# A change to a kernel

A Trainium2 kernel in raw Bass. Each change is traced through the code before it is run; then its result is given, and at the end why.

## The inputs

From the reference program:

~~~python
kernel_name = 'mk_gnn_resnorm_d1_gnn_r8_c74cbb'
_drawn_inputs = setup_inputs
def setup_inputs(seed: int=0):
    np.random.seed(seed)
    _w = jnp.asarray
    def _rec_inputs():
        import jax
        import jax.numpy as jnp
        _gk = jax.random.key(seed)
        x = -0.0003713 + 1 * jax.random.normal(jax.random.fold_in(_gk, 1), (6250, 256), jnp.float32)
        src = jax.random.randint(jax.random.fold_in(_gk, 2), (100000,), 0, 6250, jnp.int32)
        dst = jnp.minimum((6250 * jax.random.uniform(jax.random.fold_in(_gk, 3), (100000,)) ** 2.0).astype(jnp.int32), 49999)
        _o = jnp.argsort(dst, stable=True)
        src = src[_o]
        dst = dst[_o]
        edge_attr_64 = 0.000189758 + 1.00013 * jax.random.normal(jax.random.fold_in(_gk, 12), (100000, 64), jnp.float32)
        return (x, src, dst, edge_attr_64)
    x, src, dst, edge_attr_64 = _rec_inputs()
    def _L0_gnn_setup():
        import jax, jax.numpy as jnp
        import numpy as np
        N_NODES = 6250
        N_EDGES = 100000
        NODE_IN = 256
        EDGE_OUT = 64
        GLOBAL_IN = 128
        NODE_OUT = 256
        HIDDEN = 512
        N_GRAPHS = 64
        key = jax.random.key(seed)
        ks = jax.random.split(key, 8)
        x = jax.random.normal(ks[0], (N_NODES, NODE_IN), dtype=jnp.float32)
        edge_index = jax.random.randint(ks[1], (2, N_EDGES), 0, N_NODES, dtype=jnp.int64)
        edge_attr = jax.random.normal(ks[2], (N_EDGES, EDGE_OUT), dtype=jnp.float32)
        u = jax.random.normal(ks[3], (N_GRAPHS, GLOBAL_IN), dtype=jnp.float32)
        batch = jnp.sort(jax.random.randint(ks[4], (N_NODES,), 0, N_GRAPHS, dtype=jnp.int64))
        in_dim = NODE_IN + EDGE_OUT + GLOBAL_IN
        b1s = 1.0 / np.sqrt(in_dim)
        b2s = 1.0 / np.sqrt(HIDDEN)
        W1 = jax.random.uniform(ks[5], (in_dim, HIDDEN), dtype=jnp.float32, minval=-b1s, maxval=b1s)
        b1 = jnp.zeros((HIDDEN,), dtype=jnp.float32)
        W2 = jax.random.uniform(ks[6], (HIDDEN, NODE_OUT), dtype=jnp.float32, minval=-b2s, maxval=b2s)
        b2 = jnp.zeros((NODE_OUT,), dtype=jnp.float32)
        return {'x': x, 'edge_index': edge_index, 'edge_attr': edge_attr, 'u': u, 'batch': batch, 'W1': W1, 'b1': b1, 'W2': W2, 'b2': b2}
    _L0_gnn_all = _L0_gnn_setup()
    _L0_gnn_in = {k: v for k, v in _L0_gnn_all.items() if k in ('u', 'W1', 'b1', 'W2', 'b2')}
    del _L0_gnn_all
    return {'x': x, 'src': src, 'dst': dst, 'edge_attr_64': edge_attr_64, 'L0_gnn_u': _L0_gnn_in['u'], 'L0_gnn_W1': _L0_gnn_in['W1'], 'L0_gnn_b1': _L0_gnn_in['b1'], 'L0_gnn_W2': _L0_gnn_in['W2'], 'L0_gnn_b2': _L0_gnn_in['b2']}
def setup_inputs(seed=0):
    import zlib
    import numpy as np
    out = dict(_drawn_inputs(seed))
    spreads = {'L0_gnn_b1': (0.0, 0.1), 'L0_gnn_b2': (0.0, 0.1)}
    factors = {}
    for name, (base, spread) in spreads.items():
        noise = np.random.default_rng([zlib.crc32(name.encode()), seed]).standard_normal(out[name].shape)
        drawn = base * np.exp(spread * noise) if base else spread * noise
        out[name] = jnp.asarray(drawn.astype(out[name].dtype))
    for name, factor in factors.items():
        out[name] = (out[name] * factor).astype(out[name].dtype)
    return out
~~~

## The kernel

This version passes the check below. Parts that the changes do not touch are left out, as marked.

~~~python
from contextlib import ExitStack
import concourse.bass as bass
from concourse import mybir
F32 = mybir.dt.float32
F32R = mybir.dt.float32r
BF16 = mybir.dt.bfloat16
I16 = mybir.dt.int16
I32 = mybir.dt.int32
U32 = mybir.dt.uint32
U16 = mybir.dt.uint16
U8 = mybir.dt.uint8
ALU = mybir.AluOpType
ACT = mybir.ActivationFunctionType
AX = mybir.AxisListType
P = 128
NODES, DIM = 6250, 256
EDGES, FEAT = 100000, 64
HID = 512
EPS = 1e-5
NP = 125
COLS = NODES // NP
BUCKETS = COLS // 2
ROW = FEAT + 1
XPART = 112
KX = DIM // P
KH = HID // P
FULL = EDGES // P
PART_ROWS = EDGES - FULL * P
BT = 3
CB = 6
CT = BT * CB
CHUNKS = -(-(FULL + 1) // CT)
TILES = CHUNKS * CT
BATCHES = CHUNKS * CB
HALF_T = CT // 2
HALF_C = CHUNKS // 2
GROUP = 4
SLOTS = GROUP
assert (BT * P + BUCKETS * (GROUP - 1)) // GROUP <= P
MOST_GROUPS = (BT * P + BUCKETS * (GROUP - 1)) // GROUP
PLANE = FEAT + 2
PART = 3 * PLANE
NODE, ONE = FEAT, PLANE + FEAT
GROW = SLOTS * PART
SUPERS = (-(-(FULL + 1) // BT) * MOST_GROUPS + BUCKETS * (P - 1)) // P
SUPER_PAIRS = -(-SUPERS // 2)
ZERO_SUPER = 2 * SUPER_PAIRS
TRASH = (ZERO_SUPER + 2) * P
TRASH_SLOTS = CB
ZTRASH = TRASH + TRASH_SLOTS * P
CLEARS = BUCKETS + 1
SORT_ROWS = ZTRASH + CLEARS * P
SUPER_COLS = -(-SUPERS // P)
PLACES = (SLOTS - 1) * MOST_GROUPS + P
OWN = 1024
assert MOST_GROUPS * GROUP < OWN
E1 = BUCKETS + 1
PAD = 16
SOON = 24
MAGIC = 12582912.0
FAR = 1.0e6
FAR_ROW = 65000.0
BIN = BUCKETS * CT
BANK_COLS = 512 // ROW
PAIR_BANKS = -(-BUCKETS // BANK_COLS)
BANKS = 2 * PAIR_BANKS
PSUM_BUFS = 3
PAIR_BUFS = 8
HOT_BUFS = 4
BODY = 2 * PAIR_BUFS
SUP_TURNS = SUPER_PAIRS // PAIR_BUFS
ACT_SLOT = SLOTS - 1
TURN = 3
TURNS = CHUNKS // TURN
assert CHUNKS == TURNS * TURN + 2
X_FIRST = 3
X_LAST = COLS - CHUNKS - X_FIRST
LOOK = (BATCHES - SOON) // 2
X_PIECES = 10
X_PIECE = COLS * DIM // X_PIECES
X_PARTS = 5
X_PART = X_PIECES // X_PARTS
B2_AHEAD = 3
assert X_PIECES < SUP_TURNS
STEPS = COLS // 2
PAIR = 10
PAIRS = STEPS // PAIR
NW = 2 * NP
def build(nc, x, src, attr, u, w1, b1, w2, b2, out):
    sorted_rows = nc.dram_tensor("sorted_rows", [SORT_ROWS, GROW], BF16, kind="Internal").ap()
    first_d = nc.dram_tensor("first_d", [BATCHES, E1], U8, kind="Internal").ap()
    jump_d = nc.dram_tensor("jump_d", [BATCHES, E1], U16, kind="Internal").ap()
    where_d = nc.dram_tensor("where_d", [2, SUPER_COLS * P], I32, kind="Internal").ap()
# ... lines 94 to 99 left out
    with ctx:
        def sb(name, shape, dt=F32):
            return ctx.enter_context(nc.sbuf_tensor(name, shape, dt))
        def edge_sb(name, shape, dt=F32):
            return edge_ctx.enter_context(nc.sbuf_tensor(name, shape, dt))
        def pb(name, shape, dt=F32):
            return ctx.enter_context(nc.psum_tensor(name, shape, dt))
        def sem(name):
            return ctx.enter_context(nc.semaphore(name))
        ident = sb("ident", [P, P])
        b2_all = sb("b2_all", [P, DIM])
        eps_col = sb("eps_col", [P, 1])
        where_row = sb("where_row", [1, 2 * SUPER_COLS * P], I32)
        node_of = sb("node_of", [P, 2 * P], I16)
        pre = sb("pre", [P, COLS * HID // P * NP])
        stats = sb("stats", [P, 2, 2, 6])
        mv = sb("mv", [P, 2, 2, 2])
        std = sb("std", [P, 2, 2])
        rstd = sb("rstd", [P, 2, 2])
        shift = sb("shift", [P, 2, 2])
        rcount = sb("rcount", [P, COLS])
        zeros = sb("zeros", [P, P], BF16)
        w1x = edge_sb("w1x", [P, KX, HID])
        xt = edge_sb("xt", [P, KX, NP])
        u_col = edge_sb("u_col", [P, 1])
# ... lines 125 to 155 left out
        scan = [edge_sb(f"scan{a}", [P, CB, PAD + E1]) for a in range(2)]
        first_b = edge_sb("first_b", [P, CB, E1], BF16)
        first_u = edge_sb("first_u", [P, CB, E1], U8)
        total = edge_sb("total", [P, BUCKETS])
        supers = edge_sb("supers", [P, BUCKETS])
        sscan = [edge_sb(f"sscan{a}", [P, PAD + E1]) for a in range(2)]
        row_of = edge_sb("row_of", [P, CB, 1 + E1])
        jump = edge_sb("jump", [P, CB, E1], U16)
        zrow = edge_sb("zrow", [P, CLEARS])
        zlimit = edge_sb("zlimit", [P, BUCKETS])
        passed = edge_sb("passed", [P, SUPER_COLS, BUCKETS])
        bucket_at = edge_sb("bucket_at", [P, SUPER_COLS])
        bank_at = edge_sb("bank_at", [P, SUPER_COLS])
        column = edge_sb("column", [P, SUPER_COLS])
        beyond = edge_sb("beyond", [P, SUPER_COLS])
        where = edge_sb("where", [P, 2, SUPER_COLS], I32)
        edge_ctx.close()
        H_AT = (COLS * KH * NP * 4 - CHUNKS * BIN * 2) // 4
        in_bucket = pre[:, H_AT:COLS * KH * NP].bitcast(BF16)
        def scratch(at, n):
            return perm_all[:, at * TILES:at * TILES + n]
        src_i = scratch(0, TILES).bitcast(I32)
        src_f = scratch(1, TILES)
        work = scratch(2, TILES)
        node_p = scratch(3, TILES)
        node_c = scratch(4, TILES)
        bucket = payload_all[:, 0:TILES // 2].bitcast(BF16)
        assert 5 * TILES <= CB * BT * PLACES // 2 and TILES <= CB * GROW
        EARLY = X_FIRST * KH * NP
        def early(at, n):
            return pre[:, EARLY + at:EARLY + at + n]
        w1u = early(0, HID)
        x_first = early(HID, X_FIRST * DIM)
        chosen = early(HID + X_FIRST * DIM, LOOK * E1)
        jumps_at = HID + X_FIRST * DIM + LOOK * E1
        jumps = early(jumps_at, BATCHES * E1 // 2).bitcast(U16)
        first_at = jumps_at + BATCHES * E1 // 2
        first = early(first_at, BATCHES * E1 // 4).bitcast(U8)
        assert EARLY + first_at + BATCHES * E1 // 4 <= H_AT
        assert MOST_GROUPS < 256 and SORT_ROWS < FAR_ROW < 65536
        xs = sb("xs", [P, COLS * DIM])
        z_both = sb("z", [P, 2 * 2 * DIM])
        z = [z_both[:, b * 2 * DIM:(b + 1) * 2 * DIM] for b in range(2)]
        w2_raw = z_both[:, :]
        w2r = [sb(f"w2_{part}", [P, KH * DIM], F32R) for part in ("high", "low")]
        w1er = [sb(f"w1e_{part}", [rows, HID], F32R) for part, rows in (("high", P), ("low", FEAT))]
        w1e_raw = sb("w1e_raw", [P, HID])[:, :]
        h_ctx = ExitStack()
        sup_pair = [h_ctx.enter_context(nc.sbuf_tensor(f"sup{k}", [P, 2, SLOTS, PART], BF16)) for k in range(PAIR_BUFS)]
        sup = [sup_pair[k // 2][:, k % 2, :, :] for k in range(BODY)]
        onehot = [h_ctx.enter_context(nc.sbuf_tensor(f"onehot{k}", [P, SLOTS, 2 * P], BF16)) for k in range(HOT_BUFS)]
        apart = [h_ctx.enter_context(nc.sbuf_tensor(f"apart{k}", [P, 2 * P], BF16)) for k in range(2)]
        h_ctx.close()
        means = sb("means", [P, COLS * FEAT])
        mean_parts = [sb(f"mean_parts{b}", [P, 2, 2, FEAT], F32R) for b in range(2)]
        aggt = [sb(f"aggt{b}", [P, NW], F32R) for b in range(2)]
        h_r = [[sb(f"h{b}_{part}", [P, KH * NW], F32R) for part in ("high", "low")] for b in range(2)]
        place_in = [sup[k][:, :, NODE:NODE + 2].bitcast(F32) for k in range(BODY)]
        ps = pb("ps", [P, 8 * 512])
        def bank(k, n=512, at=0):
            return ps[:, k * 512 + at:k * 512 + at + n]
        count_p = bank(0, BIN)
        before_p = bank(1, CB * BUCKETS).rearrange("p (s b) -> p s b", s=CB)
        total_p = bank(2, BUCKETS)
        slot_p = [[bank(2 * a + r // 2, PART, r % 2 * 256) for r in range(SLOTS)] for a in range(PSUM_BUFS)]
        slots_p = [ps[:, 2 * a * 512:2 * a * 512 + SLOTS * 256].rearrange("p (r w) -> p r w", w=256)[:, :, 0:PART]
                   for a in range(PSUM_BUFS)]
        xt_p = bank(6, KX * NP)
        rank_p = bank(6, BIN)
        bias_p = bank(5, KH)
        pre_p = bank(7, KH * NP)
        table_p = [bank(k, min(BANK_COLS, BUCKETS - k // 2 * BANK_COLS) * ROW) for k in range(BANKS)]
        h_p = [ps[:, 2 * b * 512:(2 * b + 2) * 512] for b in range(2)]
        y_p = [bank(4 + b) for b in range(2)]
        aggt_p = [bank(6 + b, NW) for b in range(2)]
        s_fill = sem("s_fill")
        s_const = sem("s_const")
        s_clear = sem("s_clear")
        s_src = sem("s_src")
        s_node = sem("s_node")
        s_bucket = sem("s_bucket")
        s_count = sem("s_count")
        s_group = sem("s_group")
        s_prefix = sem("s_prefix")
        s_place = sem("s_place")
        s_place_out = sem("s_place_out")
        s_place_in = [sem(f"s_place_in{k}") for k in range(2)]
        s_first_x = sem("s_first_x")
        s_pick = sem("s_pick")
        s_idx = sem("s_idx")
        s_supers = sem("s_supers")
# ... lines 247 to 293 left out
        s_h_lo = sem("s_h_lo")
        s_w_hi = sem("s_w_hi")
        s_w_lo = sem("s_w_lo")
        s_y = sem("s_y")
        s_z = sem("s_z")
# ... lines 299 to 305 left out
        PSUM_FREE = PSUM_BUFS
        PERM_FREE = CB
        CONSTS = 18 + SLOTS
        SUP_FREE = BODY
        block = ctx.enter_context(nc.Block())
        @block.sync
        def _(sp):
# ... lines 313 to 317 left out
            def load_attr(a, c):
                sp.dma_start(attr_buf[a][:, 0, :, 0:FEAT],
                             attr_main[:, bass.ds(c * (CT * FEAT), CT * FEAT)].rearrange("p (t f) -> p t f", f=FEAT)
                             ).then_inc(s_attr[a], 16)
            def load_x(a, c):
                for lo, hi in ((0, XPART), (XPART, NP)):
                    sp.dma_start(x_stage[a][lo:hi, :], x_v[lo:hi, bass.ds(c * DIM + X_FIRST * DIM, DIM)]
                                 ).then_inc(s_x[a], 16)
            sp.dma_start(w1x[:, :, :], w1[0:DIM, :].rearrange("(k p) n -> p k n", p=P)).then_inc(s_first_x, 16)
            for lo, hi in ((0, XPART), (XPART, NP)):
                sp.dma_start(x_first[lo:hi, :], x_v[lo:hi, 0:X_FIRST * DIM]).then_inc(s_first_x, 16)
            sp.dma_start(w1u, w1[DIM + FEAT:DIM + FEAT + P, :]).then_inc(s_w, 16)
            with nc.allow_non_contiguous_dma(reason="a vector down the partitions"):
                sp.dma_start(u_col[:, :], u[0, :].rearrange("(p o) -> p o", o=1)).then_inc(s_w, 16)
# ... lines 332 to 349 left out
            jump_row = jump_d.rearrange("j b -> (j b)")
            for k, (lo, hi) in enumerate(((0, SOON * E1), (SOON * E1, BATCHES * E1))):
                sp.dma_start(first[:, lo:hi], first_row[lo:hi].partition_broadcast(P)).then_inc(s_place_in[k], 16)
                sp.dma_start(jumps[:, lo:hi], jump_row[lo:hi].partition_broadcast(P)).then_inc(s_place_in[k], 16)
            def turn(m):
                for a in range(TURN):
                    sp.wait_ge(s_sorted, m * (TURN * CB) + (a * CB - (TURN - 1) * CB + PERM_FREE))
                    load_attr(a, m * TURN + a)
                    sp.wait_ge(s_xt_p, m * TURN + (a - TURN + 1 + X_FIRST))
                    load_x(a, m * TURN + a)
# ... lines 360 to 373 left out
            full = FULL - (CHUNKS - 1) * CT
            sp.dma_start(attr_buf[1][:, 0, 0:full, 0:FEAT],
                         attr_main[:, (CHUNKS - 1) * CT * FEAT:FULL * FEAT].rearrange("p (t f) -> p t f", f=FEAT)
                         ).then_inc(s_attr[1], 16)
            sp.dma_start(attr_buf[1][0:PART_ROWS, 0, full, 0:FEAT], attr[FULL * P:EDGES, :]).then_inc(s_attr[1], 16)
            for c in range(TURNS * TURN, CHUNKS + X_LAST):
                sp.wait_ge(s_xt_p, c - TURN + 1 + X_FIRST)
# ... lines 381 to 388 left out
            def super_turn(m, count=PAIR_BUFS):
                sp.load(row_regs[0:count], where_row[0:1, bass.ds(m * PAIR_BUFS + SUPER_COLS * P, count)])
                for k in range(count):
                    at = sp.snap(row_regs[k], min_val=0, max_val=ZERO_SUPER * P)
                    sp.wait_ge(s_added, m * BODY + (2 * k + 2))
                    sp.dma_start(sup_pair[k][:, :, :, :].rearrange("p s r w -> p s (r w)"),
                                 sorted_rows[bass.ds(at, 2 * P), :].rearrange("(s p) w -> p s w", p=P)
                                 ).then_inc(s_sup[k], 16)
            super_turn(0)
            for half in range(2):
                sp.dma_start(w1e_raw[half * FEAT:(half + 1) * FEAT, :], w1[DIM:DIM + FEAT, :]).then_inc(s_w2, 16)
            sp.dma_start(w2_raw.rearrange("p (k n) -> p k n", n=DIM), w2.rearrange("(k p) n -> p k n", p=P)
                         ).then_inc(s_w2, 16)
            for k in range(X_PARTS):
# ... lines 403 to 410 left out
            def store_step(g, b):
                sp.wait_ge(s_out, g * 2 + 2)
                for lo, hi in ((0, XPART), (XPART, NP)):
                    sp.dma_start(out_v[lo:hi, bass.ds(g * (2 * DIM), 2 * DIM)],
                                 z[b][lo:hi, :]).then_inc(s_store[b], 16)
# ... lines 416 to 418 left out
            sp.wait_ge(s_store[1], 32 * (STEPS // 2 + 1))
        @block.gpsimd
        def _(pool):
            nc.gpsimd.memset(src_i[:, FULL:TILES], 0).then_inc(s_fill, 1)
            nc.gpsimd.memset(ones[:, :], 1.0).then_inc(s_const, 1)
            nc.gpsimd.memset(tri[:, :], 1.0).then_inc(s_const, 1)
            nc.gpsimd.memset(tri_strict[:, :], 1.0).then_inc(s_const, 1)
            nc.gpsimd.memset(ident[:, :], 0.0).then_inc(s_const, 1)
            pool.wait_ge(s_const, 4)
            nc.gpsimd.affine_select(out=tri[:, :], in_=tri[:, :], compare_op=ALU.is_ge, fill=0.0,
                                    base=0, pattern=[[1, P]], channel_multiplier=-1).then_inc(s_const, 1)
            nc.gpsimd.affine_select(out=tri_strict[:, :], in_=tri_strict[:, :], compare_op=ALU.is_ge, fill=0.0,
                                    base=-1, pattern=[[1, P]], channel_multiplier=-1).then_inc(s_const, 1)
            nc.gpsimd.affine_select(out=ident[:, :], in_=ident[:, :], compare_op=ALU.not_equal, fill=1.0,
                                    base=0, pattern=[[-1, P]], channel_multiplier=1).then_inc(s_const, 1)
            nc.gpsimd.memset(one_chunk[:, :], 0.0).then_inc(s_const, 1)
            pool.wait_ge(s_const, 8)
            nc.gpsimd.affine_select(out=tri[:, :], in_=tri[:, :], compare_op=ALU.not_equal, fill=-float(OWN),
                                    base=0, pattern=[[-1, P]], channel_multiplier=1).then_inc(s_const, 1)
            nc.gpsimd.memset(one_chunk[:, CHUNKS - 1:CHUNKS], 1.0).then_inc(s_const, 1)
            nc.gpsimd.memset(group_size[:, :], 0.0).then_inc(s_const, 1)
            nc.gpsimd.memset(zeros[:, :], 0.0).then_inc(s_const, 1)
            nc.gpsimd.memset(eps_col[:, :], EPS).then_inc(s_const, 1)
            nc.gpsimd.iota(lane_i[:, :], pattern=[[0, 1]], base=0, channel_multiplier=1).then_inc(s_const, 1)
            nc.gpsimd.iota(trash_i[:, :].rearrange("p (a s) -> p a s", s=TRASH_SLOTS),
                           pattern=[[0, BATCHES // TRASH_SLOTS], [P, TRASH_SLOTS]], base=TRASH,
                           channel_multiplier=1).then_inc(s_const, 1)
            nc.gpsimd.iota(ztrash_i[:, :], pattern=[[P, CLEARS]], base=ZTRASH, channel_multiplier=1).then_inc(s_const, 1)
            nc.gpsimd.iota(super_i[:, :], pattern=[[P, SUPER_COLS]], base=0, channel_multiplier=1).then_inc(s_const, 1)
            for r in range(SLOTS):
                at, end = r * MOST_GROUPS, (r + 1) * MOST_GROUPS if r < SLOTS - 1 else PLACES
                nc.gpsimd.iota(place_of[:, at:end], pattern=[[GROUP, end - at]], base=r - OWN,
                               channel_multiplier=0).then_inc(s_const, 1)
            nc.gpsimd.iota(node_of[:, :], pattern=[[1, 2 * P]], base=1, channel_multiplier=0).then_inc(s_const, 1)
            nc.gpsimd.memset(zero_rows[:, :], 0.0).then_inc(s_clear, 1)
            pool.wait_ge(s_const, CONSTS)
            nc.gpsimd.affine_select(out=group_size[:, :], in_=group_size[:, :], compare_op=ALU.not_equal, fill=float(GROUP),
                                    base=0, pattern=[[-1, P]], channel_multiplier=1).then_inc(s_clear, 1)
            for a in range(TURN):
                nc.gpsimd.memset(attr_buf[a][:, :, :, FEAT:PLANE], 0.0).then_inc(s_clear, 1)
            pool.wait_ge(s_clear, 2 + TURN)
            for a in range(TURN):
                nc.gpsimd.memset(attr_buf[a][:, 1, :, FEAT:FEAT + 1], 1.0).then_inc(s_clear, 1)
            zeroed = 0
            for n in range(BATCHES):
                s = n % CB
                if n == 0:
                    pool.wait_ge(s_idx, 1)
                if n == SOON:
                    pool.wait_ge(s_idx, 2)
                if n == SOON + LOOK:
                    pool.wait_ge(s_idx, 3)
                pool.wait_ge(s_pay, n + 1 + PSUM_FREE)
                pool.indirect_dma_start(
                    out=sorted_rows, out_offset=bass.IndirectOffsetOnAxis(ap=idx[:, n:n + 1], axis=0),
                    in_=payload[s][:, :], in_offset=None).then_inc(s_sent[s], 16)
                if n >= 2 * SOON and n % CB == 0 and zeroed < CLEARS:
                    if zeroed == 0:
                        pool.wait_ge(s_idx, 5)
                    pool.indirect_dma_start(
                        out=sorted_rows, out_offset=bass.IndirectOffsetOnAxis(ap=zidx[:, zeroed:zeroed + 1], axis=0),
                        in_=zero_rows[:, :], in_offset=None).then_inc(s_zero_tail, 16)
                    zeroed += 1
            assert zeroed == CLEARS
            pool.wait_ge(s_w2, 3 * 16)
            for high, whole in ((w1er[0], w1e_raw), (w2r[0], w2_raw)):
                nc.gpsimd.tensor_copy(high[:, :], whole).then_inc(s_w_hi, 1)
            for n, (low, whole, high) in enumerate(((w1er[1], w1e_raw[0:FEAT, :], w1er[0][0:FEAT, :]),
                                                    (w2r[1], w2_raw, w2r[0][:, :]))):
                pool.wait_ge(s_w_hi, n + 1)
                nc.gpsimd.tensor_tensor(low[:, :], whole, high.bitcast(F32), ALU.subtract).then_inc(s_w_lo, 1)
            pool.wait_ge(s_b2, 16)
            for k in range(X_PARTS):
                pool.wait_ge(s_xs[k], 2 * 16 * X_PART)
            def add_b2(g):
                for c in range(2 * g, 2 * g + 2):
                    column_x = xs[0:NP, c * DIM:(c + 1) * DIM]
                    nc.gpsimd.tensor_tensor(column_x, column_x, b2_all[0:NP, :], ALU.add).then_inc(s_xb, 1)
            for g in range(B2_AHEAD):
                add_b2(g)
            def low_hidden(g, b):
                for c in range(2):
                    at, end = c * KH * NP, (c + 1) * KH * NP
                    pool.wait_ge(s_relu, g * 2 + c + 1)
                    nc.gpsimd.tensor_tensor(h_r[b][1][:, at:end], pre[:, g * KH * NW + at:g * KH * NW + end],
                                            h_r[b][0][:, at:end].bitcast(F32), ALU.subtract).then_inc(s_h_lo, 1)
            pool.sem_inc(s_h_lo, 4)
            for g in range(STEPS):
                low_hidden(g, g % 2)
                if g + B2_AHEAD < STEPS:
                    add_b2(g + B2_AHEAD)
        @block.scalar
        def _(act):
            act.sem_inc(s_pay, PSUM_FREE)
            def node_column(a, c):
                nc.scalar.copy(attr_buf[a][:, 0, :, NODE + 1:NODE + 2], node_at[:, bass.ds(c * CT, CT)].unsqueeze(2)
                               ).then_inc(s_aux, 1)
            def evacuate(c, s, first=False):
                if not first:
                    act.wait_ge(s_sent[s], c * 16)
                act.wait_ge(s_sorted, c * CB + (s + 1 + PERM_FREE))
                nc.scalar.copy(payload[s][:, :].rearrange("p (r w) -> p r w", w=PART), slots_p[s % PSUM_BUFS]).then_inc(s_pay, 1)
            def save_xt(d):
                act.wait_ge(s_xt_p, d + 1)
                act.wait_ge(s_pre_p, d + 1)
                nc.scalar.copy(xt[:, :, :], xt_p.rearrange("p (k n) -> p k n", n=NP)).then_inc(s_xt, 1)
            def save_pre(d):
                act.wait_ge(s_pre_p, d + 2)
                act.sem_inc(s_own_act, 1)
                for k in range(KH):
                    last = nc.scalar.activation(pre[:, bass.ds(d * (KH * NP) + k * NP, NP)], pre_p[:, k * NP:(k + 1) * NP],
                                                ACT.Identity, bias=hid_bias[:, k:k + 1])
                last.then_inc(s_pre, 1)
            def chunk(c, a, first=False, x_before=True, ahead=True):
                for s in range(CB):
                    evacuate(c, s, first)
                    if s == 0 and x_before:
                        save_pre(c + (X_FIRST - 1))
                    if s == 1 and ahead:
                        node_column((a + 1) % TURN, c + 1)
                    if s == CB - 3:
                        save_xt(c + X_FIRST)
# ... lines 541 to 564 left out
            def super_turn(m, count=BODY):
                for k in range(0, count, 2):
                    act.wait_ge(s_sup[k // 2], m * 16 + 16)
                    act.wait_ge(s_added, m * BODY + (k + 1 + SUP_FREE - HOT_BUFS))
                    nc.scalar.activation(apart[k // 2 % 2][:, :], node_of[:, :], ACT.Abs, scale=-1.0,
                                         bias=place_in[k][:, ACT_SLOT, :]).then_inc(s_apart, 1)
                    act.wait_ge(s_apart, m * PAIR_BUFS + (k // 2 + 1))
                    nc.scalar.activation(onehot[k % HOT_BUFS][:, ACT_SLOT, :], apart[k // 2 % 2][:, :], ACT.Relu, scale=-1.0,
                                         bias=1.0).then_inc(s_hot_a, 1)
# ... lines 574 to 576 left out
            def save_aggt(g, b):
                act.wait_ge(s_aggt_p, g + (1 + PAIR))
                act.wait_ge(s_h_p, g + 1)
                nc.scalar.copy(aggt[b][:, :], aggt_p[b]).then_inc(s_aggt, 1)
            def relu(g, b):
                act.wait_ge(s_hsum, g * 2 + (2 + 4))
                act.wait_ge(s_y, g + 1)
                act.sem_inc(s_own_act, 1)
                nc.scalar.activation(h_r[b][0][:, :], pre[:, bass.ds(g * (KH * NW), KH * NW)], ACT.Relu).then_inc(s_h, 1)
                act.wait_ge(s_h, g + 1)
                act.sem_inc(s_own_act, 1)
                for c in range(2):
                    half = pre[:, bass.ds(g * (KH * NW) + c * (KH * NP), KH * NP)]
                    nc.scalar.activation(half, half, ACT.Relu).then_inc(s_relu, 1)
            def deviation(g, b):
                act.wait_ge(s_mv, g * 2 + 2)
                nc.scalar.activation(std[0:NP, b, :], mv[0:NP, b, :, 1], ACT.Sqrt,
                                     bias=eps_col[0:NP, :]).then_inc(s_std, 1)
            def normalize(g, b):
                act.wait_ge(s_shift, g + 1)
                for c in range(2):
                    nc.scalar.activation(z[b][0:NP, c * DIM:(c + 1) * DIM], z[b][0:NP, c * DIM:(c + 1) * DIM],
                                         ACT.Identity, scale=rstd[0:NP, b, c:c + 1],
                                         bias=shift[0:NP, b, c:c + 1]).then_inc(s_out, 1)
            def step(g, b, left=STEPS):
                deviation(g, b)
                if left > 3:
                    save_aggt(g + 3, 1 - b)
                if left > 2:
                    relu(g + 2, b)
                normalize(g, b)
# ... lines 608 to 615 left out
            for g in range(PAIRS * PAIR, STEPS):
                step(g, g % 2, STEPS - g)
        @block.tensor
        def _(pe):
            pe.sem_inc(s_sorted, PERM_FREE)
            pe.wait_ge(s_const, CONSTS)
            pe.sem_inc(s_pre, 1)
            def transpose_x(d, x_rows):
                for k in range(KX):
                    last = nc.tensor.transpose(xt_p[:, k * NP:(k + 1) * NP], x_rows[:, k * P:(k + 1) * P],
                                               ident[0:NP, 0:NP])
                last.then_inc(s_xt_p, 1)
            def first_layer_x(d):
                pe.wait_ge(s_xt, d + 1)
                pe.wait_ge(s_pre, d + 1)
                for k in range(KH):
                    for c in range(KX):
                        last = nc.tensor.matmul(pre_p[:, k * NP:(k + 1) * NP], w1x[:, c, k * P:(k + 1) * P],
                                                xt[:, c, :], start=(c == 0), stop=(c == KX - 1))
                last.then_inc(s_pre_p, 1)
            pe.wait_ge(s_first_x, 3 * 16)
            pe.wait_ge(s_w, 2 * 16)
            for k in range(KH):
                last = nc.tensor.matmul(bias_p[:, k:k + 1], w1u[:, k * P:(k + 1) * P], u_col[:, :],
                                        start=True, stop=True)
            last.then_inc(s_bias_p, 1)
            def transpose_first(d):
                transpose_x(d, x_first[0:NP, d * DIM:(d + 1) * DIM])
            def count(c):
                return nc.tensor.matmul(count_p[0:CHUNKS, :], one_chunk[:, CHUNKS - 1 - c:2 * CHUNKS - 1 - c],
                                        in_bucket[:, c * BIN:(c + 1) * BIN], start=(c == 0), stop=(c == CHUNKS - 1))
            transpose_first(0)
# ... lines 648 to 655 left out
            for c in range(HALF_C, CHUNKS):
                last = count(c)
            last.then_inc(s_count, 1)
            first_layer_x(2)
            pe.wait_ge(s_group, 4)
            for k in range(CB):
                nc.tensor.matmul(total_p, ones[0:CHUNKS, :], groups_b[0:CHUNKS, k, :], start=(k == 0), stop=(k == CB - 1))
            nc.tensor.matmul(before_p[0:CHUNKS, :, :], tri_strict[0:CHUNKS, 0:CHUNKS], groups_b[0:CHUNKS, :, :],
                             start=True, stop=False)
            for k in range(CB - 1):
                last = nc.tensor.matmul(
                    before_p[0:CHUNKS, k + 1:CB, :], ones[0:CHUNKS, 0:CHUNKS],
                    groups_b[0:CHUNKS, k, :].unsqueeze(1).to_broadcast([CHUNKS, CB - 1 - k, BUCKETS]),
                    start=False, stop=(k == CB - 2))
            last.then_inc(s_prefix, 1)
            def rank(c):
                rows = rank_p.rearrange("p (n t) -> p n t", t=BT)
                hots = in_bucket[:, bass.ds(c * BIN, BIN)].rearrange("p (n t) -> p n t", t=BT)
                nc.tensor.matmul(rank_p, tri[:, :], in_bucket[:, bass.ds(c * BIN, BIN)], start=True, stop=False)
                for earlier in range(1, BT):
                    nc.tensor.matmul(rows[:, :, earlier:BT], ones[:, :], hots[:, :, 0:BT - earlier],
                                     start=False, stop=False)
                begin = first_b[0:CHUNKS, :, 0:BUCKETS].rearrange("c s b -> c b s").unsqueeze(3).to_broadcast(
                    [CHUNKS, BUCKETS, CB, BT])
                nc.tensor.matmul(rank_p.rearrange("p (b s t) -> p b s t", s=CB, t=BT),
                                 group_size[0:CHUNKS, bass.ds(c, 1)].to_broadcast([CHUNKS, P]), begin,
                                 start=False, stop=True).then_inc(s_rank_p, 1)
            def sort_batch(c, a, s):
# ... lines 684 to 688 left out
                for r in range(SLOTS):
                    for t in range(BT):
                        places = perm[s][:, t, r * MOST_GROUPS:r * MOST_GROUPS + P]
                        last = nc.tensor.matmul(slot_p[s % PSUM_BUFS][r].rearrange("p (h f) -> p h f", f=PLANE), places,
                                                parts[:, :, s * BT + t, :, 1], start=(t == 0 and r % 2 == 0),
                                                stop=(t == BT - 1 and r % 2 == 1))
                last.then_inc(s_sorted, 1)
            def chunk(c, m, a, ranks=True):
                pe.wait_ge(s_aux, c + 1)
                for s in range(CB - 2):
                    sort_batch(c, a, s)
                pe.wait_ge(s_pos, c + 2 if ranks else CHUNKS)
                pe.wait_ge(s_x[a], m * 32 + 32)
                transpose_x(c + X_FIRST, x_stage[a][0:NP, :])
                sort_batch(c, a, CB - 2)
                sort_batch(c, a, CB - 1)
                first_layer_x(c + X_FIRST)
                if ranks:
                    rank(c + 2)
# ... lines 708 to 723 left out
            for k in range(BANKS):
                nc.tensor.matmul(table_p[k], zeros[:, :], zeros[:, 0:1].to_broadcast([P, table_p[k].shape[1]]),
                                 start=True, stop=False)
            pe.sem_inc(s_added, SUP_FREE)
            pe.wait_ge(s_where_in, 16)
            table_regs = [pe.alloc_register(f"table_reg{k}") for k in range(BODY)]
            def super_turn(m, count=BODY):
                pe.load(table_regs[0:count], where_row[0:1, bass.ds(m * BODY, count)])
                at = [pe.snap(table_regs[k], min_val=0, max_val=(PAIR_BANKS - 1) * 1024 + (BANK_COLS - 1) * ROW)
                      for k in range(count)]
                for k in range(count):
                    pe.wait_ge(s_hot_d, m * BODY + (k + 1))
                    if k % 2 == 0:
                        pe.wait_ge(s_hot_a, m * PAIR_BUFS + (k // 2 + 1))
                    for r in range(SLOTS):
                        for h in range(2):
                            for part in range(3):
                                last = nc.tensor.matmul(ps[:, bass.ds(at[k] + h * 512, ROW)],
                                                        onehot[k % HOT_BUFS][:, r, h * P:(h + 1) * P],
                                                        sup[k][:, r, part * PLANE:part * PLANE + ROW],
                                                        start=False, stop=False)
                    last.then_inc(s_added, 1)
            with pe.Fori(0, SUP_TURNS) as m:
                super_turn(m)
            super_turn(SUP_TURNS, 2 * SUPER_PAIRS - SUP_TURNS * BODY)
            for k in range(BANKS):
                last = nc.tensor.matmul(table_p[k], zeros[:, :], zeros[:, 0:1].to_broadcast([P, table_p[k].shape[1]]),
                                        start=False, stop=True)
            last.then_inc(s_table, 1)
            pe.wait_ge(s_w_lo, 2)
            pe.wait_ge(s_agg, 4)
            pe.sem_inc(s_aggt_p, PAIR)
            pe.sem_inc(s_h_p, 2)
            pe.sem_inc(s_y, 2)
            def transpose_means(g, b):
                if g >= 2:
                    pe.wait_ge(s_aggt, g - 1)
                pe.wait_ge(s_mean_lo, g + 1)
                for c in range(2):
                    both = mean_parts[b][0:NP, c, :, :].rearrange("p s f -> p (s f)")
                    last = nc.tensor.transpose(aggt_p[b][:, c * NP:(c + 1) * NP], both.bitcast(F32), ident[0:NP, 0:NP])
                last.then_inc(s_aggt_p, 1)
            def first_layer_edges(g, b):
                pe.wait_ge(s_aggt, g + 1)
                if g == 1:
                    pe.wait_ge(s_agg, 6)
                pe.wait_ge(s_hsum, g * 2 + 2)
                for k in range(KH):
                    at = k // 2 * 512 + k % 2 * NW
                    nc.tensor.matmul(h_p[b][:, at:at + NW], w1er[0][:, k * P:(k + 1) * P], aggt[b][:, :],
                                     start=True, stop=False)
                    last = nc.tensor.matmul(h_p[b][:, at:at + NW], w1er[1][:, k * P:(k + 1) * P], aggt[b][0:FEAT, :],
                                            start=False, stop=True)
                last.then_inc(s_h_p, 1)
            def second_layer(g, b):
                if g == 0:
                    pe.wait_ge(s_agg, BANKS)
                pe.wait_ge(s_h, g + 1)
                pe.wait_ge(s_z, g * 2 + 2)
                for c in range(2):
                    for part in range(2):
                        if part == 1:
                            pe.wait_ge(s_h_lo, g * 2 + (c + 1 + 4))
                        for k in range(KH):
                            at = (c * KH + k) * NP
                            for w_part in range(2 - part):
                                last = nc.tensor.matmul(y_p[b][0:NP, c * DIM:(c + 1) * DIM],
                                                        h_r[b][part][:, at:at + NP],
                                                        w2r[w_part][:, k * DIM:(k + 1) * DIM],
                                                        start=(part == k == w_part == 0), stop=(part == 1 and k == KH - 1))
                last.then_inc(s_y, 1)
            transpose_means(0, 0)
            transpose_means(1, 1)
            first_layer_edges(0, 0)
            for g in range(STEPS):
                if g + 2 < STEPS:
                    transpose_means(g + 2, g % 2)
                if g + 1 < STEPS:
                    first_layer_edges(g + 1, 1 - g % 2)
                second_layer(g, g % 2)
        @block.vector
        def _(dve):
            nc.vector.memset(bucket, 99.0).then_inc(s_node, 1)
            for a in range(2):
                nc.vector.memset(scan[a][:, :, :], 0.0).then_inc(s_supers, 1)
                nc.vector.memset(sscan[a][:, :], 0.0).then_inc(s_supers, 1)
            nc.vector.memset(row_of[:, :, 0:1], 0.0).then_inc(s_supers, 1)
            nc.vector.memset(row_of[:, :, E1:1 + E1], FAR_ROW).then_inc(s_supers, 1)
            dve.wait_ge(s_src, 2 * 16)
            nc.vector.tensor_copy(src_f, src_i).then_inc(s_node, 1)
            dve.wait_ge(s_node, 2)
            nc.vector.tensor_scalar(work, src_f, 1.0 / COLS, -0.5 + 0.5 / COLS, ALU.mult, ALU.add).then_inc(s_node, 1)
            dve.wait_ge(s_node, 3)
            nc.vector.tensor_scalar(node_p, work, MAGIC, MAGIC, ALU.add, ALU.subtract).then_inc(s_node, 1)
            dve.wait_ge(s_node, 4)
            nc.vector.scalar_tensor_tensor(node_c, node_p, -float(COLS), src_f, ALU.mult, ALU.add).then_inc(s_node, 1)
            dve.wait_ge(s_node, 5)
            nc.vector.tensor_scalar(work, node_c, 0.5, -0.25, ALU.mult, ALU.add).then_inc(s_node, 1)
            dve.wait_ge(s_node, 6)
            nc.vector.tensor_scalar(src_f, work, MAGIC, MAGIC, ALU.add, ALU.subtract).then_inc(s_node, 1)
            dve.wait_ge(s_node, 7)
            nc.vector.tensor_copy(bucket[:, 0:FULL], src_f[:, 0:FULL]).then_inc(s_bucket, 1)
# ... lines 826 to 838 left out
            def rest(h, a, loaded):
                dve.wait_ge(s_attr[a], loaded)
                at = slice(h * HALF_T, (h + 1) * HALF_T)
                high = attr_buf[a][:, 0, at, 0:FEAT].bitcast(BF16).rearrange("p t (f w) -> p t f w", w=2)[:, :, :, 1]
                nc.vector.tensor_tensor(attr_buf[a][:, 1, at, 0:FEAT], attr_buf[a][:, 0, at, 0:FEAT], high,
                                        ALU.subtract).then_inc(s_rest, 1)
            def low_part(c, h, a):
                dve.wait_ge(s_rest, c * 2 + (h + 1))
                at = slice(h * HALF_T, (h + 1) * HALF_T)
                middle = attr_buf[a][:, 1, at, 0:FEAT].bitcast(BF16).rearrange("p t (f w) -> p t f w", w=2)[:, :, :, 1]
                nc.vector.tensor_tensor(attr_buf[a][:, 2, at, 0:FEAT], attr_buf[a][:, 1, at, 0:FEAT], middle,
                                        ALU.subtract).then_inc(s_low, 1)
            def place(c):
                dve.wait_ge(s_rank_p, c + 1)
                nc.vector.tensor_reduce(pos[:, bass.ds(c * CT, CT)], rank_p.rearrange("p (b t) -> p t b", b=BUCKETS),
                                        AX.X, ALU.min).then_inc(s_pos, 1)
# ... lines 855 to 866 left out
            nc.vector.tensor_scalar(groups[0:CHUNKS, :, :], groups[0:CHUNKS, :, :], MAGIC, MAGIC,
                                    ALU.add, ALU.subtract).then_inc(s_group, 1)
            dve.wait_ge(s_group, 3)
            nc.vector.tensor_copy(groups_b[0:CHUNKS, :, :], groups[0:CHUNKS, :, :]).then_inc(s_group, 1)
# ... lines 871 to 885 left out
            nc.vector.tensor_scalar(sscan[0][:, PAD + 1:PAD + E1], supers[:, :], MAGIC, MAGIC,
                                    ALU.add, ALU.subtract).then_inc(s_supers, 1)
            for k in range(5):
                dve.wait_ge(s_supers, 9 + k)
# ... lines 890 to 893 left out
            dve.wait_ge(s_supers, 14)
            rows = row_of[0:CHUNKS, :, 1:E1]
            nc.vector.scalar_tensor_tensor(rows, super_of[0:CHUNKS, 0:BUCKETS].unsqueeze(1).to_broadcast([CHUNKS, CB, BUCKETS]),
                                           float(P), begin[0:CHUNKS, :, 0:BUCKETS], ALU.mult, ALU.subtract).then_inc(s_supers, 1)
            dve.wait_ge(s_supers, 15)
            nc.vector.tensor_tensor(rows, rows, before_p[0:CHUNKS, :, :], ALU.add).then_inc(s_supers, 1)
            dve.wait_ge(s_supers, 16)
            nc.vector.tensor_tensor(jump[0:CHUNKS, :, :], row_of[0:CHUNKS, :, 1:1 + E1], row_of[0:CHUNKS, :, 0:E1],
                                    ALU.subtract).then_inc(s_place, 1)
            dve.wait_ge(s_const, CONSTS)
            nc.vector.tensor_copy(lane[:, 0:1], lane_i[:, :]).then_inc(s_pick, 1)
# ... lines 905 to 908 left out
            def find_rows(k, lo, hi):
                dve.wait_ge(s_place_in[min(k, 1)], 2 * 16)
                dve.wait_ge(s_pick, 5 + 2 * k)
                n = (hi - lo) * E1
                nc.vector.scalar_tensor_tensor(chosen[:, 0:n], first[:, lo * E1:hi * E1], lane[:, 0:1],
                                               jumps[:, lo * E1:hi * E1], ALU.is_le, ALU.mult).then_inc(s_pick, 1)
                dve.wait_ge(s_pick, 6 + 2 * k)
                nc.vector.tensor_reduce(picked[:, lo:hi], chosen[:, 0:n].rearrange("p (j b) -> p j b", b=E1),
                                        AX.X, ALU.add).then_inc(s_pick, 1)
                dve.wait_ge(s_pick, 7 + 2 * k)
                nc.vector.scalar_tensor_tensor(idx[:, lo:hi], picked[:, lo:hi], lane[:, 0:1], trash[:, lo:hi],
                                               ALU.add, ALU.min).then_inc(s_idx, 1)
            place(0)
            def find_places(c, s):
                dve.wait_ge(s_pos, c + 1)
                dve.wait_ge(s_sorted, c * CB + (s + 1))
                for t in range(BT):
                    last = nc.vector.tensor_scalar(perm[s][:, t, :], place_of[:, :],
                                                   pos[:, bass.ds(c * CT + (s * BT + t), 1)], None, ALU.is_equal)
                last.then_inc(s_perm, 1)
            def chunk(c, a, loaded, look=None):
                ahead = (a + 1) % TURN
# ... lines 931 to 982 left out
            dve.wait_ge(s_lookup, 10)
            nc.vector.tensor_scalar(bank_at[:, :], bank_at[:, :], MAGIC, MAGIC, ALU.add, ALU.subtract
                                    ).then_inc(s_lookup, 1)
            nc.vector.tensor_scalar(column[:, :], column[:, :], float(ROW), None, ALU.mult).then_inc(s_lookup, 1)
# ... lines 987 to 989 left out
            def turn(m):
                for a in range(TURN):
                    chunk(m * TURN + a, a, m * 16 + (16 if a < TURN - 1 else 32))
# ... lines 993 to 999 left out
            def super_turn(m, count=BODY):
                for k in range(count):
                    if k % 2 == 0:
                        dve.wait_ge(s_sup[k // 2], m * 16 + 16)
                    dve.wait_ge(s_added, m * BODY + (k + 1 + SUP_FREE - HOT_BUFS))
                    for r in range(SLOTS - 1 + k % 2):
                        last = nc.vector.tensor_scalar(onehot[k % HOT_BUFS][:, r, :], node_of[:, :], place_in[k][:, r, :],
                                                       None, ALU.is_equal)
                    last.then_inc(s_hot_d, 1)
            with dve.Fori(0, SUP_TURNS) as m:
                super_turn(m)
# ... lines 1011 to 1016 left out
            def table_bank(k):
                lo = k // 2 * BANK_COLS
                hi = min(lo + BANK_COLS, BUCKETS)
                return lo, hi, table_p[k].rearrange("p (c r) -> p c r", r=ROW)
            counts = rcount[:, :].rearrange("p (b h) -> p h b", h=2)
            for k in range(BANKS):
                lo, hi, sums = table_bank(k)
                nc.vector.tensor_scalar(counts[:, k % 2, lo:hi].unsqueeze(2), sums[:, :, FEAT:ROW], 1.0, None, ALU.max
                                        ).then_inc(s_rc, 1)
            dve.wait_ge(s_rc, BANKS)
            nc.vector.reciprocal(rcount[:, :], rcount[:, :]).then_inc(s_rc, 1)
            dve.wait_ge(s_rc, BANKS + 1)
            dve.wait_ge(s_w_lo, 2)
            mean_of = means[:, :].rearrange("p (b h f) -> p h b f", h=2, f=FEAT)
            def mean(k):
                lo, hi, sums = table_bank(k)
                nc.vector.tensor_tensor(mean_of[:, k % 2, lo:hi, :], sums[:, :, 0:FEAT],
                                        counts[:, k % 2, lo:hi].unsqueeze(2).to_broadcast([P, hi - lo, FEAT]),
                                        ALU.mult).then_inc(s_agg, 1)
            def hidden_sum(g, b):
                dve.wait_ge(s_h_p, g + 3)
                both = pre[:, bass.ds(g * (2 * KH * NP), 2 * KH * NP)].rearrange("p (c k n) -> p k c n", c=2, n=NP)
                for r in range(2):
                    nc.vector.tensor_tensor(
                        both[:, 2 * r:2 * r + 2, :, :],
                        h_p[b][:, r * 512:r * 512 + 2 * NW].rearrange("p (k c n) -> p k c n", k=2, c=2),
                        both[:, 2 * r:2 * r + 2, :, :], ALU.add).then_inc(s_hsum, 1)
            def split_means(g, b):
                dve.wait_ge(s_aggt_p, g + (PAIR - 1))
                two = means[0:NP, bass.ds(g * (2 * FEAT), 2 * FEAT)].rearrange("p (c f) -> p c f", f=FEAT)
                high, low = mean_parts[b][0:NP, :, 0, :], mean_parts[b][0:NP, :, 1, :]
                nc.vector.tensor_copy(high, two).then_inc(s_mean_hi, 1)
                dve.wait_ge(s_mean_hi, g + 1)
                nc.vector.tensor_tensor(low, two, high.bitcast(F32), ALU.subtract).then_inc(s_mean_lo, 1)
            def moments(g, b, before):
                dve.wait_ge(s_xb, g * 2 + 2)
# ... lines 1053 to 1065 left out
            def finish_norm(g, b):
                dve.wait_ge(s_std, g + 1)
                nc.vector.reciprocal(rstd[0:NP, b, :], std[0:NP, b, :]).then_inc(s_rstd, 1)
                dve.wait_ge(s_rstd, g + 1)
                nc.vector.scalar_tensor_tensor(shift[0:NP, b, :], mv[0:NP, b, :, 0], -1.0, rstd[0:NP, b, :],
                                               ALU.mult, ALU.mult).then_inc(s_shift, 1)
            def step(m, s, left=STEPS):
                g = m * PAIR + s
                if left > 3:
                    split_means(g + 3, 1 - s % 2)
                moments(g, s % 2, m * PAIR + s // 2 * 2)
                if left > 2:
                    hidden_sum(g + 2, s % 2)
                finish_norm(g, s % 2)
# ... lines 1080 to 1094 left out
_INS = ["x", "src", "edge_attr_64", "L0_gnn_u", "L0_gnn_W1", "L0_gnn_b1", "L0_gnn_W2", "L0_gnn_b2"]
def kernel(**inputs):
# ... lines 1097 to 1102 left out
    for name in _INS:
        a = _np.ascontiguousarray(inputs[name])
        arrays[f"in_{name}"] = a
        args.append(nc.dram_tensor(f"in_{name}", a.shape, _mybir.dt.from_np(a.dtype), kind="ExternalInput").ap())
    out = nc.dram_tensor("out_0", (NODES, DIM), F32, kind="ExternalOutput").ap()
# ... lines 1108 to 1111 left out
~~~

## The check

Each version is built for the chip and then run in the instruction-level simulator with its race detector on. The run must end, and the outputs must be finite and agree with the reference within bounds. A version can fail by a data race, a semaphore race, a deadlock, NaN or inf, wrong values, a read of memory that it has not written, or a refusal by the build. The simulator fills memory that was never written with NaN and refuses most reads of bytes that still belong to an earlier tile.

## Change 1, to the kernel above

~~~diff
--- before.py
+++ after.py
@@ -198,7 +198,7 @@
         z = [z_both[:, b * 2 * DIM:(b + 1) * 2 * DIM] for b in range(2)]
         w2_raw = z_both[:, :]
         w2r = [sb(f"w2_{part}", [P, KH * DIM], F32R) for part in ("high", "low")]
-        w1er = [sb(f"w1e_{part}", [rows, HID], F32R) for part, rows in (("high", P), ("low", FEAT))]
+        w1er = [sb(f"w1e_{part}", [P, HID], F32R) for part in ("high", "low")]
         w1e_raw = sb("w1e_raw", [P, HID])[:, :]
         h_ctx = ExitStack()
         sup_pair = [h_ctx.enter_context(nc.sbuf_tensor(f"sup{k}", [P, 2, SLOTS, PART], BF16)) for k in range(PAIR_BUFS)]
@@ -483,10 +483,11 @@
             pool.wait_ge(s_w2, 3 * 16)
             for high, whole in ((w1er[0], w1e_raw), (w2r[0], w2_raw)):
                 nc.gpsimd.tensor_copy(high[:, :], whole).then_inc(s_w_hi, 1)
-            for n, (low, whole, high) in enumerate(((w1er[1], w1e_raw[0:FEAT, :], w1er[0][0:FEAT, :]),
-                                                    (w2r[1], w2_raw, w2r[0][:, :]))):
-                pool.wait_ge(s_w_hi, n + 1)
-                nc.gpsimd.tensor_tensor(low[:, :], whole, high.bitcast(F32), ALU.subtract).then_inc(s_w_lo, 1)
+            nc.gpsimd.memset(w1er[1][FEAT:P, :].bitcast(F32), 0.0).then_inc(s_w_hi, 1)
+            for n, (low, whole, high) in enumerate(((w1er[1][0:FEAT, :], w1e_raw[0:FEAT, :], w1er[0][0:FEAT, :]),
+                                                    (w2r[1][:, :], w2_raw, w2r[0][:, :]))):
+                pool.wait_ge(s_w_hi, 3)
+                nc.gpsimd.tensor_tensor(low, whole, high.bitcast(F32), ALU.subtract).then_inc(s_w_lo, 1)
             pool.wait_ge(s_b2, 16)
             for k in range(X_PARTS):
                 pool.wait_ge(s_xs[k], 2 * 16 * X_PART)
@@ -772,7 +773,7 @@
                     at = k // 2 * 512 + k % 2 * NW
                     nc.tensor.matmul(h_p[b][:, at:at + NW], w1er[0][:, k * P:(k + 1) * P], aggt[b][:, :],
                                      start=True, stop=False)
-                    last = nc.tensor.matmul(h_p[b][:, at:at + NW], w1er[1][:, k * P:(k + 1) * P], aggt[b][0:FEAT, :],
+                    last = nc.tensor.matmul(h_p[b][:, at:at + NW], w1er[1][:, k * P:(k + 1) * P], aggt[b][:, :],
                                             start=False, stop=True)
                 last.then_inc(s_h_p, 1)
             def second_layer(g, b):
~~~

### Trace

1. The diff, hunk by hunk.
- Hunk 1: `w1er[1]` ("w1e_low", F32R) grows from [64, 512] to [128, 512]; `w1er[0]` keeps its shape.
- Hunk 2: a new GpSimd `memset` of `w1er[1][FEAT:P, :].bitcast(F32)` increments `s_w_hi`; both subtracts wait `s_w_hi >= 3` in place of `n + 1`; the first subtract writes `w1er[1][0:FEAT, :]`.
- Hunk 3: the second matmul of `first_layer_edges` reads `aggt[b][:, :]` and all 128 partitions of `w1er[1]`, into `h_p[b]`.

2. Space. A row of `w1er[1]` is 512 × 4 = 2048 bytes before and after. The allocator reserves a tensor's bytes on all 128 partitions whatever its partition count, so no address moves and no total grows.

3. `s_w_hi` counts. The increments are: copy into `w1er[0]` (1), copy into `w2r[0]` (2), memset (3). Trip n = 0 waits for 3, trip n = 1 waits for 3 again. Could different increments meet the wait? Three is the full total of the printed increments, so it is met only when all three instructions have completed. No other printed line waits on `s_w_hi`. All three come before the wait in the Pool stream and depend only on `pool.wait_ge(s_w2, 3 * 16)`, which three DMAs (two halves of `w1e_raw`, one `w2_raw`) fill to 48. No deadlock arises here.

4. Neighbours on GpSimd. The Trainium skill, GPSIMD Engine Reference, warns that consecutive Pool instructions are no barrier between the Q7 cores. The memset's neighbours before it write `w1er[0]` and `w2r[0]` and read `w1e_raw` and `z_both`: other tensors. The subtract after it writes partitions 0 to 63 of `w1er[1]`, disjoint from 64 to 127, and stands behind the wait for 3 in any case. That wait also covers the subtracts' reads of `high`.

5. Do the bytes of partitions 64 to 127 have an earlier user? `w1er` is allocated after `edge_ctx.close()` and before `h_ctx`, so it may lie over edge-phase tensors but not over `sup_pair` or `onehot`. The memset stands behind `s_w2 >= 48`. Those DMAs are issued after `super_turn(0)` on the sync queue, and the waits just ahead of it (lines 381 to 388) are left out. The copies into `w1er[0]` and `w2r[0]`, the allocations on either side of `w1er[1]`, write all 128 partitions behind the same single wait, and the DMAs behind `s_w2` themselves write post-close tensors. The memset therefore starts no earlier than the first printed writes into this reused region; the printed lines show no edge-phase access left open at that point.

6. Order from memset to the new read. The chain is memset, `s_w_hi` = 3, both subtracts, `s_w_lo` = 2, then `pe.wait_ge(s_w_lo, 2)`, which precedes `first_layer_edges(0, 0)` in the PE stream. All 128 partitions of `w1er[1]` are written under that name before the first read, at g = 0, and never rewritten through g = 24.

7. The wider read of `aggt[b]`. `save_aggt` copies `aggt_p[b]`, 128 partitions × NW = 250, into `aggt[b][:, :]`; the transpose input is `mean_parts[b][0:NP, c]` flattened to 2 × 64 = 128 columns, so rows 0 to 63 hold the high means and rows 64 to 127 the low means. `pe.wait_ge(s_aggt, g + 1)` guards the read. The overwrite at g + 2 waits `s_h_p >= (g + 2) + 1`; with the 2 preset, that is the increment on `last` of step g: for g = 0, value 3; for g = 22, value 25. The increment sits on the very matmul that was widened, the final one of the step.

8. Values. The second matmul gives low W × high means over rows 0 to 63, plus 0.0 × low means over rows 64 to 127. The low means are `two - high`, finite because `counts` is clamped by `max` with 1.0. The added terms are zero, and the sum is unchanged.

9. PSUM. For k = 0, 1, 2, 3, `at` = 0, 250, 512, 762; each output of 250 columns stays in one bank (250 to 500, 762 to 1012). The start and stop flags are untouched and each group closes before the next `start=True`. The operand shapes are now K = 128, M = 128, N = 250, with both operands starting at partition 0.

10. Legality of the new operands. The memset targets SBUF, which GpSimd may write; it starts at partition 64 and spans 64 partitions, dim 0 stepping one row, 4-byte aligned. The remaining question is dtype: this write goes through `.bitcast(F32)` into a tensor that a matmul consumes as F32R. Every printed writer of a matmul's F32R operand names the F32R view as its output: `tensor_copy(high[:, :], ...)`, the subtracts into `low`, `nc.scalar.copy(aggt[b][:, :], ...)`, the Relu into `h_r[b][0]`, `low_hidden` into `h_r[b][1]`. `bitcast(F32)` on such tensors appears only on reads. The Trainium skill, DMA: Bandwidth & Descriptors, states that a float32r destination always involves a cast, so writing F32R is a conversion and not a relabelling. The memset skips that conversion, and hunk 3 makes the matmul read exactly those bytes as F32R.

11. Does the build reject a float32r matmul operand whose producer wrote plain float32? The Trainium skill does not say. What the printed lines show is that this is the sole F32-typed producer feeding an F32R matmul input, against a pattern otherwise kept without exception, and that the kernel routes even DMA-loaded weights through `w1e_raw` and a GpSimd copy to obtain F32R. Numerically 0.0 needs no rounding, but a build check sees the instruction's output dtype, not its value. The suspicion stays open and concerns the build, which comes before any simulation.

12. Weighing. Semaphores (step 3), ordering (steps 4, 6, 7), written memory (step 6) and values (step 8) close on printed lines; step 5 leaves a small remainder in omitted waits. The one unclosed point is the F32-typed memset feeding the F32R matmul. It is independent of schedule and would be met first. The deliberate F32R typing of every other producer makes a refusal somewhat more likely than not. If the build accepts it, the riskiest new access is the read of `w1er[1][64:128]`, closed by `pe.wait_ge(s_w_lo, 2)`, and the version should pass. The forecast is a refusal by the build.

Verdict before the run: the build refuses it (chance of passing: 40 in 100).

### Result

The version failed with a data race.

~~~text
RaceCondition: Serialization hazard (Pool instruction with Q7 core 4 writing SBUF partitions 64-79 then Pool instruction with Q7 core 0 writing SBUF partitions 64-79): the earlier instruction is Pool instruction #328 and engine Pool is only synchronized with Pool instructions through #36 when the current instruction issues; two Q7 cores both reading, or both writing, the same 16 SBUF partitions at the same time can corrupt data and hang the Pool engine (seen on trn2 hardware). Make the Pool engine wait for the earlier instruction's completion before it issues the current one.
Earlier instruction:
I-2279 :  PL TensorCopy out=[dt.float32r@w2_high_set:[[1024, 128], [1, 1024]]] in=[dt.float32@z_set:[[1024, 128], [1, 1024]]]  update:S[s_w_hi]++1
Current instruction:
I-2280 :  PL Memset out=[dt.float32@w1e_low_set+32768:[[512, 64], [1, 512]]] mode=Const constant=0  update:S[s_w_hi]++1
~~~

## Trying a fix

The earlier instruction, I-2279 (Pool instruction #328), is the `tensor_copy` into `w2r[0]` over 128 partitions; its Q7 core 4 writes partitions 64-79. The current one, I-2280, is the new memset. Its offset of 32768 elements is 64 rows of 512, so it starts at partition 64. Cores are counted from that start: core 0 writes 64-79. No wait lies between them, and Pool is synchronized only through #36, so both cores may write those partitions together. Different tensors, step 4's argument, do not help. The added memset line set this off. A repair can hold the memset until both copies complete. The wait for 3 comes after it, too late for this pair but enough for both subtracts. No other printed Pool compute instruction starts above partition 0.

~~~diff
--- before.py
+++ after.py
@@ -484,4 +484,5 @@
             for high, whole in ((w1er[0], w1e_raw), (w2r[0], w2_raw)):
                 nc.gpsimd.tensor_copy(high[:, :], whole).then_inc(s_w_hi, 1)
+            pool.wait_ge(s_w_hi, 2)
             nc.gpsimd.memset(w1er[1][FEAT:P, :].bitcast(F32), 0.0).then_inc(s_w_hi, 1)
             for n, (low, whole, high) in enumerate(((w1er[1][0:FEAT, :], w1e_raw[0:FEAT, :], w1er[0][0:FEAT, :]),
~~~

Only the two copies can bring `s_w_hi` to 2, since the memset's increment comes after the wait. Both copies are therefore finished when the memset issues, and the wait for 3 still separates it from the subtracts. The new wait needs nothing issued later, so no deadlock follows, and space is unchanged. The remaining risks are the F32-typed zeros read as F32R and an earlier user of the newly written upper partitions; both look small. Chance of passing: 90 in 100.

The patched version passed the check.

The run confirms that waiting for both copies removes the reported race, and the check found no second fault; the patched version was not run on a chip. The wait cures the fault and keeps the whole change. It gives up the overlap of the memset with the copies. The F32-typed zeros read as F32R passed too.

## Why change 1 failed

The deciding rule comes from the message and holds on trn2: two Q7 cores must not both write, or both read, the same 16 partitions at once, even in different tensors. Before the change, the copies and subtracts here all started at partition 0, so even where no wait held one behind another, each block of partitions stayed with one core. The message reports corruption and hangs on trn2.

The trace in hindsight. Step 4 looked at the right pair and cleared it: the memset's neighbours "write `w1er[0]` and `w2r[0]` and read `w1e_raw` and `z_both`: other tensors." It assumed that only shared bytes matter between Pool instructions and never asked which core serves which partitions. Step 10 noted "it starts at partition 64" only as legal. The code showed the oddity: every other printed GpSimd compute instruction starts at partition 0, and this one follows a 128-partition copy with no wait.

Steps 10 to 12 ranked the F32-typed memset first. The build accepted it, and the patched version keeps `.bitcast(F32)`. The page cited in step 10 speaks of casts during DMA, not of engine writes feeding a matmul. Step 12's claim that ordering closes at step 4 is false, and so is its claim that the memset's type is the one unclosed point. Step 5 is wrong to put `w2r[0]` beside `w1er[1]`: the code allocates `w1er[0]` just before it and `w1e_raw` just after it. That slip did not bear on the failure. The counts in steps 3, 7 and 9 recount correctly.

To carry over. When a change adds or moves a GpSimd compute instruction, changes where its operands start, or removes a wait, look at the Pool compute instructions before and after it with no wait or explicit drain between that shows the earlier one complete. Check whether two of them both write, or both read, the same 16 partitions from different start partitions, so that different Q7 cores serve them, even in different tensors; the checker reports that as a race between Q7 cores.
